# Feeding the row gathers from the persistent index tables instead of a per-group index ring, and the bookkeeping around that

A Trainium2 kernel in raw Bass, reviewed for correctness before it was run.

## The reference

~~~python
import numpy as np
import jax
import jax.numpy as jnp
def _softmax(x, axis=-1):
    return jax.nn.softmax(x, axis=axis)
def _gelu(x):
    return jax.nn.gelu(x, approximate=True)
def _silu(x):
    return jax.nn.silu(x)
def _sigmoid(x):
    return jax.nn.sigmoid(x)
def _layernorm(x, axis=-1, eps=1e-05):
    m = jnp.mean(x, axis=axis, keepdims=True)
    v = jnp.var(x, axis=axis, keepdims=True)
    return (x - m) / jnp.sqrt(v + eps)
def _scatter_add(tgt, idx, src, axis=0):
    return tgt.at[idx].add(src)
def _segment_sum(src, seg, n):
    return jax.ops.segment_sum(src, seg, n)
kernel_name = 'mk_gnn_preln_d2_gnn_r32_9a9099'
def setup_inputs(seed: int=0):
    np.random.seed(seed)
    _w = jnp.asarray
    def _rec_inputs():
        import jax
        import jax.numpy as jnp
        _gk = jax.random.key(seed)
        x = -0.0003713 + 1 * jax.random.normal(jax.random.fold_in(_gk, 1), (50000, 128), jnp.float32)
        _s = jax.random.randint(jax.random.fold_in(_gk, 2), (25000,), 0, 50000, jnp.int32)
        _d = jax.random.randint(jax.random.fold_in(_gk, 3), (25000,), 0, 50000, jnp.int32)
        _loop = jnp.arange(50000, dtype=jnp.int32)
        src = jnp.concatenate([_s, _d, _loop])
        dst = jnp.concatenate([_d, _s, _loop])
        _o = jnp.argsort(dst, stable=True)
        src = src[_o]
        dst = dst[_o]
        edge_attr_64 = -5.16925e-05 + 1.00005 * jax.random.normal(jax.random.fold_in(_gk, 11), (1650000, 64), jnp.float32)
        return (x, src, dst, edge_attr_64)
    x, src, dst, edge_attr_64 = _rec_inputs()
    def _L0_gnn_setup():
        import jax, jax.numpy as jnp
        import numpy as np
        N_NODES = 3125
        N_EDGES = 50000
        IN_CH = 128
        HID_CH = 128
        NEG_SLOPE = 0.01
        key = jax.random.key(seed)
        ks = jax.random.split(key, 8)
        scale_in = 1.0 / np.sqrt(IN_CH)
        scale_h = 1.0 / np.sqrt(HID_CH)
        return {'x': jax.random.normal(ks[0], (N_NODES, IN_CH), dtype=jnp.float32), 'edge_index': jax.random.randint(ks[1], (2, N_EDGES), 0, N_NODES, dtype=jnp.int64), 'Wl1': jax.random.normal(ks[2], (HID_CH, IN_CH), dtype=jnp.float32) * scale_in, 'bl1': jnp.zeros((HID_CH,), dtype=jnp.float32), 'Wr1': jax.random.normal(ks[3], (HID_CH, IN_CH), dtype=jnp.float32) * scale_in, 'Wlh': jax.random.normal(ks[4], (2, HID_CH, HID_CH), dtype=jnp.float32) * scale_h, 'blh': jnp.zeros((2, HID_CH), dtype=jnp.float32), 'Wrh': jax.random.normal(ks[5], (2, HID_CH, HID_CH), dtype=jnp.float32) * scale_h}
    _L0_gnn_all = _L0_gnn_setup()
    _L0_gnn_in = {k: v for k, v in _L0_gnn_all.items() if k in ('Wl1', 'bl1', 'Wr1', 'Wlh', 'blh', 'Wrh')}
    del _L0_gnn_all
    def _L1_gnn_setup():
        import jax, jax.numpy as jnp
        import numpy as np
        NEG_SLOPE = 0.2
        key = jax.random.key(seed)
        ks = jax.random.split(key, 10)
        N, E, D, ED = (3125, 50000, 128, 64)
        x = jax.random.normal(ks[0], (N, D), dtype=jnp.float32)
        edge_index = jax.random.randint(ks[1], (2, E), 0, N, dtype=jnp.int32)
        edge_attr = jax.random.normal(ks[2], (E, ED), dtype=jnp.float32)
        s = 1.0 / np.sqrt(D)
        W = jax.random.normal(ks[3], (D, D), dtype=jnp.float32) * s
        att_src = jax.random.normal(ks[4], (D,), dtype=jnp.float32) * s
        att_dst = jax.random.normal(ks[5], (D,), dtype=jnp.float32) * s
        bias = jnp.zeros((D,), dtype=jnp.float32)
        We = jax.random.normal(ks[6], (ED, D), dtype=jnp.float32) / np.sqrt(ED)
        be = jnp.zeros((D,), dtype=jnp.float32)
        return {'x': x, 'edge_index': edge_index, 'edge_attr': edge_attr, 'W': W, 'att_src': att_src, 'att_dst': att_dst, 'bias': bias, 'We': We, 'be': be}
    _L1_gnn_all = _L1_gnn_setup()
    _L1_gnn_in = {k: v for k, v in _L1_gnn_all.items() if k in ('W', 'att_src', 'att_dst', 'bias', 'We', 'be')}
    del _L1_gnn_all
    return {'x': x, 'src': src, 'dst': dst, 'edge_attr_64': edge_attr_64, 'L0_gnn_Wl1': _L0_gnn_in['Wl1'], 'L0_gnn_bl1': _L0_gnn_in['bl1'], 'L0_gnn_Wr1': _L0_gnn_in['Wr1'], 'L0_gnn_Wlh': _L0_gnn_in['Wlh'], 'L0_gnn_blh': _L0_gnn_in['blh'], 'L0_gnn_Wrh': _L0_gnn_in['Wrh'], 'L1_gnn_W': _L1_gnn_in['W'], 'L1_gnn_att_src': _L1_gnn_in['att_src'], 'L1_gnn_att_dst': _L1_gnn_in['att_dst'], 'L1_gnn_bias': _L1_gnn_in['bias'], 'L1_gnn_We': _L1_gnn_in['We'], 'L1_gnn_be': _L1_gnn_in['be']}
def reference(x, src, dst, edge_attr_64, L0_gnn_Wl1, L0_gnn_bl1, L0_gnn_Wr1, L0_gnn_Wlh, L0_gnn_blh, L0_gnn_Wrh, L1_gnn_W, L1_gnn_att_src, L1_gnn_att_dst, L1_gnn_bias, L1_gnn_We, L1_gnn_be):
    import jax
    import jax.numpy as jnp
    def _L0_gnn_ref(x, edge_index, Wl1, bl1, Wr1, Wlh, blh, Wrh):
        import jax, jax.numpy as jnp
        import numpy as np
        N_NODES = 3125
        N_EDGES = 50000
        IN_CH = 128
        HID_CH = 128
        NEG_SLOPE = 0.01
        N = x.shape[0]
        src = edge_index[0]
        dst = edge_index[1]
        deg = jax.ops.segment_sum(jnp.ones_like(dst, dtype=x.dtype), dst, num_segments=N)
        inv_deg = (1.0 / jnp.maximum(deg, 1.0))[:, None]
        def sage_conv(h, Wl, b, Wr):
            agg = jax.ops.segment_sum(h[src], dst, num_segments=N) * inv_deg
            return agg @ Wl.T + b + h @ Wr.T
        h = jax.nn.leaky_relu(sage_conv(x, Wl1, bl1, Wr1), NEG_SLOPE)
        for i in range(Wlh.shape[0]):
            h = jax.nn.leaky_relu(sage_conv(h, Wlh[i], blh[i], Wrh[i]), NEG_SLOPE)
        return h
    def _L1_gnn_ref(x, edge_index, edge_attr, W, att_src, att_dst, bias, We, be):
        import jax, jax.numpy as jnp
        import numpy as np
        NEG_SLOPE = 0.2
        N = x.shape[0]
        edge_feat = edge_attr @ We + be
        h = x @ W
        loop = jnp.arange(N, dtype=edge_index.dtype)
        src = jnp.concatenate([edge_index[0], loop])
        dst = jnp.concatenate([edge_index[1], loop])
        a_s = h @ att_src
        a_d = h @ att_dst
        e = jax.nn.leaky_relu(a_s[src] + a_d[dst], NEG_SLOPE)
        seg_max = jax.ops.segment_max(e, dst, num_segments=N)
        e = jnp.exp(e - seg_max[dst])
        denom = jax.ops.segment_sum(e, dst, num_segments=N)
        alpha = e / (denom[dst] + 1e-16)
        out = jax.ops.segment_sum(h[src] * alpha[:, None], dst, num_segments=N)
        return out + bias
    edge_index = jnp.stack([src, dst])
    h = jnp.maximum(_layernorm(x, axis=-1), 0.0)
    x = x + _L0_gnn_ref(h, edge_index, L0_gnn_Wl1, L0_gnn_bl1, L0_gnn_Wr1, L0_gnn_Wlh, L0_gnn_blh, L0_gnn_Wrh)
    h = jnp.maximum(_layernorm(x, axis=-1), 0.0)
    x = x + _L1_gnn_ref(h, edge_index, edge_attr_64, L1_gnn_W, L1_gnn_att_src, L1_gnn_att_dst, L1_gnn_bias, L1_gnn_We, L1_gnn_be)
    return x
_drawn_inputs = setup_inputs
def setup_inputs(seed=0):
    import zlib
    import numpy as np
    out = dict(_drawn_inputs(seed))
    spreads = {'L0_gnn_bl1': (0.0, 0.1),
     'L0_gnn_blh': (0.0, 0.1),
     'L1_gnn_bias': (0.0, 0.1),
     'L1_gnn_be': (0.0, 0.1)}
    factors = {'L1_gnn_att_dst': 3.175}
    for name, (base, spread) in spreads.items():
        noise = np.random.default_rng([zlib.crc32(name.encode()), seed]).standard_normal(out[name].shape)
        drawn = base * np.exp(spread * noise) if base else spread * noise
        out[name] = jnp.asarray(drawn.astype(out[name].dtype))
    for name, factor in factors.items():
        out[name] = (out[name] * factor).astype(out[name].dtype)
    return out
~~~

## The kernel before

This version passed the check below.

Parts that the change does not touch are left out, as marked.

~~~python
import concourse.bass as bass
from concourse import mybir
from contextlib import ExitStack
F32 = mybir.dt.float32
BF16 = mybir.dt.bfloat16
I32 = mybir.dt.int32
ALU = mybir.AluOpType
ACT = mybir.ActivationFunctionType
AX = mybir.AxisListType
P = 128
N = 50000
E = 100000
D = 128
TILE = 2 * P
NG = -(-N // TILE)
NPAD = NG * TILE
TAIL = N - (NG - 1) * TILE
BEYOND = 1 << 20
NW = 3
SG = 4
NSG = NG // SG
SW = 2 * SG + 1
NWIN = NSG * SW
CH = 5
RUN = CH * P
BAND = [0, 0, 1, 1, 1]
HALF = NG // 2
UNROLL = 12
WRING = UNROLL // SG * SW
MRING = SW
RING = 4
DEEP = 12
GRING = UNROLL // SG
NRING = 6
NT = -(-N // P)
NE = -(-E // P)
TAIL_T = N - (NT - 1) * P
NAT_P, NAT = 125, 800
CW = 132
FAR = float(1 << 18)
NOWHERE = -1000.0
BIG = 2.0 ** 126
CUT = 2.0 ** 100
LAYERS = 3
EP = (E // (RUN + 1) + 2) * (RUN + 1)
class Step:
# ... lines 47 to 63 left out
    def at(self, d):
        return Step(self.i, self.off + d)
    def uses(self, ring):
        return self.off // ring if self.i is None else (UNROLL // ring) * self.i + self.off // ring
def steps(eng, late, body):
    for t in range(NG + late):
        body(Step(None, t))
def ahead(s, d):
    return [s.at(k) for k in range(d + 1)] if s.i is None and s.t == 0 else [s.at(d)]
def in_phase(q):
    return NG // DEEP + (q < NG % DEEP)
def gathered(q):
    return NW if q % SG == 0 else NW - 1
def columns(n):
# ... lines 78 to 96 left out
def build(nc, x, src, dst, wl1, bl1, wr1, wlh, blh, wrh, w_gat, att_s, att_d, bias, out):
    ctx = ExitStack()
    with ctx:
        def sb(name, shape, dt=F32):
            return ctx.enter_context(nc.sbuf_tensor(name, shape, dt))
        def sem(name):
            return ctx.enter_context(nc.semaphore(name))
        tab = [nc.dram_tensor(f"tab{i}", [2 * NPAD, D], F32).ap() for i in range(2)]
        gen_h = nc.dram_tensor("gen_h", [NT * P, CW], F32).ap()
        gen_s = nc.dram_tensor("gen_s", [NT * P, CW], F32).ap()
        edges = [nc.dram_tensor(f"edges{i}", [EP], I32).ap() for i in range(2)]
        tab_c = nc.dram_tensor("tab_c", [NPAD, CW], F32).ap()
        x1_d = nc.dram_tensor("x1_d", [NPAD, D], F32).ap()
        ident = sb("ident", [P, P])
        ones = sb("ones", [P, P])
        iota_i = sb("iota_i", [P, RUN], I32)
        iota = sb("iota", [P, RUN])
        iota_c = sb("iota_c", [P, NW * P], BF16)
        iota_b = sb("iota_b", [P, TILE], BF16)
        part_i = sb("part_i", [P, 2], I32)
        part = sb("part", [P, 2])
        thr = sb("thr", [P, 2])
# ... lines 119 to 124 left out
        b_bc = sb("b_bc", [P, LAYERS + 1, D])
        d_nat = sb("d_nat", [NAT_P, NAT], I32)
        d_nxt = sb("d_nxt", [NAT_P, NAT], I32)
        s_nat = sb("s_nat", [NAT_P, NAT], I32)
        cmp_n = sb("cmp_n", [NAT_P, NAT])
        cmp_m = sb("cmp_m", [NAT_P, NAT])
        first = sb("first", [NAT_P, P])
        pad = sb("pad", [2, (EP - E) // 2], I32)
        row_d = sb("row_d", [HALF, 2, NAT], I32)
        row_i = sb("row_i", [HALF, 2], I32)
        row_c = sb("row_c", [HALF, 2])
        in_row = sb("in_row", [HALF, 2])
        e_first = sb("e_first", [HALF, 2])
        start_i = sb("start_i", [HALF, 2], I32)
        run_s = sb("run_s", [HALF, 2, RUN + 1], I32)
        run_d = sb("run_d", [HALF, 2, RUN + 1], I32)
        w_a = sb("w_a", [HALF, RUN])
        w_b = sb("w_b", [HALF, RUN])
        w_valid = [cmp_m[0:HALF, 0:RUN], cmp_n[0:HALF, 0:RUN]]
        w_int = sb("w_int", [HALF, 2, RUN], I32)
        qty = sb("qty", [HALF, 4, RUN])
        extra = sb("extra", [HALF, 1])
        half_n = sb("half_n", [HALF, 4])
        over = sb("over", [HALF, 4])
        lead = sb("lead", [HALF, 5])
        zero4 = sb("zero4", [HALF, 4])
        odd_i = sb("odd_i", [HALF, 1], I32)
        even = sb("even", [HALF, 1])
        carry = sb("carry", [HALF, 1])
        shift_m = sb("shift_m", [HALF, HALF])
        off_h = sb("off_h", [HALF, 2, 2])
        step_h = sb("step_h", [HALF, 2])
        stat = sb("stat", [P, 8])
        stat_sb = sb("stat_sb", [1, 8])
        flag_f = sb("flag_f", [1, 8])
        flag = sb("flag", [1, 1], I32)
        place = sb("place", [P, NG, CH])
        vals = sb("vals", [P, NG, CH, 4], BF16)
        cmask = sb("cmask", [P, 2, CH, TILE], BF16)
        placed = sb("placed", [P, NWIN, 4])
        idx = sb("idx", [P, NWIN], I32)
        dcol = sb("dcol", [P, NWIN])
        empty = sb("empty", [P, NWIN])
        ibuf = sb("ibuf", [P, GRING, SW], I32)
        rows = sb("rows", [P, WRING, CW])
        sage = sb("sage", [P, 26 * D * 2])
        own = sage[:, 0:2048].rearrange("p (r j d) -> p r j d", r=RING, j=2)
        xin = sb("xin", [P, RING, 2, D])
        mask = sb("mask", [P, MRING, TILE])
        gu = sage[:, 2048:4096].rearrange("p (r j d) -> p r j d", r=RING, j=2)
        h = sage[:, 4096:4608].rearrange("p (b d) -> p b d", b=2)
        h_t = sage[:, 4608:5120].rearrange("p (b d) -> p b d", b=2)
        act = sage[:, 5120:5376].rearrange("p (j d) -> p j d", j=2)
        zed = sage[:, 5376:5632].rearrange("p (j d) -> p j d", j=2)
        x1 = sage[:, 5632:6144].rearrange("p (b j d) -> p b j d", b=2, j=2)
        x1b = sage[:, 6144:6656].rearrange("p (b j d) -> p b j d", b=2, j=2)
        early = gu[0:HALF, :, :, :].rearrange("p r j d -> p (r j d)")
        w_hi = early[:, 0:RUN]
        w_d = early[:, RUN:3 * RUN].rearrange("p (q e) -> p q e", q=2)
        cnt = sb("cnt", [P, 2])
        inv = sb("inv", [P, NG, 2])
        bst = sb("bst", [P, 2, 6])
        mv = sb("mv", [P, 2, 2, 2])
        std = sb("std", [P, 2, 2])
        rstd = sb("rstd", [P, 2, 2])
        nmr = sb("nmr", [P, 2, 2])
        own_c = sb("own_c", [P, DEEP, 2, CW])
        cut = sb("cut", [P, WRING, TILE], BF16)
        prob = sage[:, 0:2304].rearrange("p (w n) -> p w n", w=SW)
        node_of = sage[:, 2304:3840].bitcast(BF16).rearrange("p (r e) -> p r e", r=NRING)
        x1c = sage[:, 3840:5376].rearrange("p (r j d) -> p r j d", r=NRING, j=2)
# ... lines 196 to 206 left out
        pself = sb("pself", [P, 2 * SG])
        pself_2 = sb("pself_2", [P, GRING, 2 * SG])
        edge_v = sb("edge_v", [P, SW, 2])
        ez = sb("ez", [P, SW])
        el = sb("el", [P, SW])
        ed = sb("ed", [P, GRING, SW])
        dsum = sb("dsum", [P, 2])
        rden = sb("rden", [P, 2])
        low = sb("low", [P, P])
        se = sb("se", [P, 2], I32)
        g_row = sb("g_row", [P, CW])
        g_dst = sb("g_dst", [P, CW])
# ... lines 219 to 226 left out
        g1 = sb("g1", [P, 8])
        w_idx = sb("w_idx", [P, 1], I32)
        g_x = sb("g_x", [P, D])
        g_x1 = sb("g_x1", [P, D])
        g_x1b = sb("g_x1b", [P, D])
        g_h = sb("g_h", [P, D])
        g_t = sb("g_t", [P, 2 * P])
        g_st = sb("g_st", [P, 6])
        g_mv = sb("g_mv", [P, 2])
        g_out = sb("g_out", [P, D])
        bank = [ctx.enter_context(nc.psum_tensor(f"bank{i}", [P, 512], F32)) for i in range(8)]
        ps_agg = [bank[0], bank[1]]
        ps_t = [bank[2], bank[3]]
        ps_g = [bank[4], bank[5]]
        ps_u = [bank[6], bank[7]]
        ps_place = [bank[0], bank[1], bank[0]]
        ps_z = [bank[0], bank[1]]
        ps_e = bank[2]
        ps_o = bank[4:8]
        def pair(bk, w=D, stride=D):
            return bk[:, 0:2 * stride].rearrange("p (j w) -> p j w", j=2)[:, :, 0:w]
        names = ("const_g const_v prep_v prep_p prep_ld nat_ld nxt_ld wt_ld row_ld run_ld "
                 "wt_ps wt_cp first_ps idx_g cm_done pl_ps pl_cp prep_end "
                 "x_ld0 x_ld1 x_ld2 x_ld3 own_ld0 own_ld1 own_ld2 own_ld3 ibuf_cp mask_done agg_done cnt_v inv_v "
                 "z_v h_v ln_v ln_a rs_v nmr_v h_a tr_done ht_cp dense_done g_cp u_cp st0 st1 st2 "
                 "st3 x1_v x1b_v stx0 stx1 "
                 "one_v turn cl0 cl1 cl2 cl3 cl4 cl5 cl6 cl7 cl8 cl9 cl10 cl11 cx0 cx1 cx2 cx3 cx4 cx5 cut_v sc_a zm_done "
                 "mx_v mt_a ad_a fs_v pf_a br_done hs_v pr_a t1_v "
                 "pv_done res_v cd_v bn_v out0 out1 zrow flag_v flag_ps wg_cp flag_rdy "
                 "ge_ld0 ge_rows0 ge_st0 ge_ld1 ge_rows1 ge_st1 ge_ld2 ge_rows2 ge_st2 ge_ld3 ge_rows3 ge_st3 "
                 "gn_ld0 gn_st0 gn_ld1 gn_st1 gn_ld2 gn_st2 gn_ld3 gn_st3 gn_ld4 gn_st4 ge_v ge_a ge_m gn_v gn_a "
                 "gn_m low_g edge_st prep_seq turn_v turn_s chain_v chain_ps shift_g").split()
        S = {n: sem(n) for n in names}
        row_ld = [sem(f"row_ld{q}") for q in range(DEEP)]
        def rows_there(eng, g, ph):
            eng.wait_ge(row_ld[g.q], 16 * gathered(g.q) * ((ph - 1) * in_phase(g.q) + g.uses(DEEP) + 1))
        block = ctx.enter_context(nc.Block())
        def tab_rows(t, p):
            return tab[p][bass.ds(t * (2 * TILE), 2 * TILE), :].rearrange("(j p r) d -> p j (r d)", j=2, r=2)
        def node_rows(a, t):
            return a[bass.ds(t * TILE, TILE), :].rearrange("(j p) d -> p j d", j=2)
        def sync_program(eng):
            wt = S["wt_ld"]
            eng.dma_start(w_raw[:, 0, :], wl1).then_inc(wt, 16)
            eng.dma_start(w_raw[:, 1, :], wr1).then_inc(wt, 16)
# ... lines 272 to 297 left out
        def fast_sync(eng):
# ... lines 299 to 308 left out
            def phase0(s):
                for g in ahead(s, 2):
                    if g.there:
                        wait(eng, S["h_a"], g.t - RING + 1)
# ... lines 313 to 349 left out
            def phase_c(s):
                for g in ahead(s, 4):
                    if g.there:
                        wait(eng, S["res_v"], g.t - DEEP + 1)
                        eng.dma_start(own_c[:, g.q, :, :], node_rows(tab_c, g.t)).then_inc(S[f"cl{g.q}"], 16)
                g = s.at(-3)
# ... lines 356 to 368 left out
        def gpsimd_program(eng):
# ... lines 370 to 396 left out
            for q in range(2):
                eng.indirect_dma_start(out=row_d[:, q, :], out_offset=None,
                                       in_=dst.rearrange("(p a) -> p a", a=NAT),
                                       in_offset=bass.IndirectOffsetOnAxis(ap=row_i[:, q:q + 1], axis=0)
                                       ).then_inc(S["row_ld"], 16)
            eng.wait_ge(S["prep_v"], 2)
            eng.wait_ge(S["edge_st"], 64)
            view = [a.rearrange("(p a) -> p a", a=RUN + 1) for a in edges]
            for q in range(2):
                for a, to in zip(view, (run_s, run_d)):
                    eng.indirect_dma_start(out=to[:, q, :], out_offset=None, in_=a,
                                           in_offset=bass.IndirectOffsetOnAxis(ap=start_i[:, q:q + 1], axis=1)
                                           ).then_inc(S["run_ld"], 16)
            eng.wait_ge(S["flag_rdy"], 1)
            ok = eng.value_load(flag[0:1, 0:1], min_val=0, max_val=1)
            with eng.If(ok):
                fast_gpsimd(eng)
            with eng.Else():
                general_gpsimd(eng)
        def fast_gpsimd(eng):
            eng.wait_ge(S["zrow"], 2)
            for ph in range(1, LAYERS + 2):
                ka = (ph - 1) * NG
                for r in range(RING):
                    eng.wait_ge(S[f"st{r}"], 16 * (ph * NG // RING))
                table = tab[(ph - 1) % 2] if ph <= LAYERS else tab_c
                width = D if ph <= LAYERS else CW
                last = 2 * NPAD - 1 if ph <= LAYERS else NPAD - 1
                def gathers(s):
                    if not s.there:
                        return
                    eng.wait_ge(S["ibuf_cp"], (ph - 1) * NSG + s.uses(SG) + 1)
                    if ph <= LAYERS:
                        wait(eng, S["agg_done"], ka + s.t - DEEP + 2)
                    else:
                        wait(eng, S["pv_done"], s.t - DEEP + 2)
                    if s.i is not None:
                        eng.sem_inc(S["turn"], 1)
                    for w in s.new:
                        eng.indirect_dma_start(out=rows[:, s.win[w], 0:width], out_offset=None, in_=table,
                                               in_offset=bass.IndirectOffsetOnAxis(
                                                   ap=ibuf[:, s.g, 2 * s.k + w:2 * s.k + w + 1], axis=0),
                                               bounds_check=last, oob_is_err=False
                                               ).then_inc(row_ld[s.q], 16)
                if ph == LAYERS + 1:
                    eng.wait_ge(S["agg_done"], LAYERS * NG)
                steps(eng, 0, gathers)
        def scalar_program(eng):
            for n in range(7):
                eng.wait_ge(S["wt_ps"], n + 1)
                to = wcat[:, n // 2, (n % 2) * D:(n % 2 + 1) * D] if n < 6 else w_t[:, :]
                eng.activation(to, bank[n][:, 0:P], ACT.Copy).then_inc(S["wt_cp"], 1)
            eng.activation(wg[:, 0:D], w_raw[:, 6, :], ACT.Copy).then_inc(S["wt_cp"], 1)
            eng.wait_ge(S["wt_ps"], 8)
            eng.activation(wg[:, D:D + 2], bank[0][:, 0:2], ACT.Copy).then_inc(S["wg_cp"], 1)
            for q in range(2):
                for k in range(4):
                    n = 4 * q + k
                    eng.wait_ge(S["prep_p"], n + 1)
                    view = bank[n % 4 + 2][:, 0:CH * HALF].rearrange("p (c t) -> p t c", c=CH)
                    to = place[:, :, :].rearrange("p (t u) c -> p t u c", u=2)[:, :, q, :] if k == 0 else \
                        vals[:, :, :, k - 1].rearrange("p (t u) c -> p t u c", u=2)[:, :, q, :]
                    eng.activation(to, view, ACT.Copy).then_inc(S["pl_cp"], 1)
            eng.wait_ge(S["flag_rdy"], 1)
            ok = eng.value_load(flag[0:1, 0:1], min_val=0, max_val=1)
# ... lines 462 to 465 left out
        def fast_scalar(eng):
# ... lines 467 to 469 left out
            def norm(g, k, kb, tile, at):
                eng.wait_ge(S["nmr_v"], k + 1)
                wait(eng, S["tr_done"], kb + g.t - 1)
                for j in range(2):
                    a = eng.activation(h[:, g.b, j * D:(j + 1) * D], tile[:, at, j, :], ACT.Relu,
                                       bias=nmr[:, g.b, j:j + 1], scale=rstd[:, g.b, j:j + 1])
                a.then_inc(S["h_a"], 1)
            def ht_copy(g, kb):
                eng.wait_ge(S["tr_done"], kb + g.t + 1)
                wait(eng, S["dense_done"], kb + g.t - 1)
                eng.activation(h_t[:, g.b, :], ps_t[g.b][:, 0:2 * P], ACT.Copy).then_inc(S["ht_cp"], 1)
            def g_copy(g, kb, width=D):
                eng.wait_ge(S["dense_done"], kb + g.t + 1)
                wait(eng, S[f"st{g.r}"], 16 * (kb // RING + g.uses(RING)))
                eng.activation(gu[:, g.r, :, 0:width], pair(ps_g[g.b], width, TILE), ACT.Copy).then_inc(S["g_cp"], 1)
            def phase0(s):
                if s.at(-1).there:
                    norm_scale(s.at(-1), s.t - 1)
                if s.at(-2).there:
                    norm(s.at(-2), s.t - 2, 0, xin, s.at(-2).r)
                if s.at(-3).there:
                    ht_copy(s.at(-3), 0)
                if s.at(-4).there:
                    g_copy(s.at(-4), 0)
                o = s.at(-2)
                if o.there and o.k == SG - 1:
                    eng.wait_ge(S["pl_ps"], o.t + 1)
                    eng.activation(placed[:, bass.ds(o.w - 2 * o.k, SW), 0:3],
                                   ps_place[o.g][:, 0:SW * 4].rearrange("p (w v) -> p w v", v=4)[:, :, 0:3],
                                   ACT.Copy).then_inc(S["prep_end"], 1)
            steps(eng, 4, phase0)
            def idx_copy(g, ph):
                for n in range(SG):
                    f = g.at(n)
                    wait(eng, row_ld[f.q], 16 * gathered(f.q) * ((ph - 1) * in_phase(f.q) + f.uses(DEEP)))
                eng.activation(ibuf[:, g.g, :], idx[:, bass.ds(g.w, SW)], ACT.Copy,
                               scale=1.0 if ph <= LAYERS else 0.5).then_inc(S["ibuf_cp"], 1)
            eng.wait_ge(S["idx_g"], 1)
            for ph in range(1, LAYERS + 1):
                kb = ph * NG
                def phase(s):
                    if ph == LAYERS and s.at(-2).there:
                        norm(s.at(-2), NG + s.t - 2, kb, x1, s.b)
                    if ph == LAYERS and s.at(-3).there:
                        ht_copy(s.at(-3), kb)
                    o = s.at(-3 if ph < LAYERS else -5)
                    if o.there:
                        g_copy(o, kb, D if ph < LAYERS else D + 2)
                    for g in ahead(s, 8):
                        if g.there and g.k == 0:
                            idx_copy(g, ph)
                    if ph < LAYERS and s.at(-1).there:
                        ht_copy(s.at(-1), kb)
                    if ph == LAYERS and s.at(-1).there:
                        norm_scale(s.at(-1), NG + s.t - 1)
                steps(eng, 5 if ph == LAYERS else 3, phase)
            def phase_c(s):
                for g in ahead(s, 8):
                    if g.there and g.k == 0:
                        idx_copy(g, LAYERS + 1)
                if s.there:
                    eng.wait_ge(S["cut_v"], s.t + 1)
                    rows_there(eng, s, LAYERS + 1)
                    wait(eng, S["zm_done"], s.t - 2)
                    for w in s.new:
                        a, b = columns(2 * s.k + w)
                        m = eng.activation(score[:, 2 * s.k + w, a:b], cut[:, s.win[w], a:b], ACT.Identity,
                                           bias=rows[:, s.win[w], D:D + 1])
                    m.then_inc(S["sc_a"], 1)
                o = s.at(-1)
                if o.there:
                    eng.wait_ge(S["mx_v"], o.t + 1)
                    wait(eng, S["br_done"], o.uses(SG) - 1)
                    eng.activation(node_of[:, o.n, :], ps_z[o.b][:, :], ACT.Identity, scale=1.0 / CUT,
                                   bias=ones[:, 0:1]).then_inc(S["mt_a"], 1)
                    if s.k == 0:
                        eng.wait_ge(S["fs_v"], 10 * o.uses(SG) + 5)
                        eng.activation(pself[:, :], dself[:, :], ACT.Exp).then_inc(S["pf_a"], 1)
                o = s.at(-5)
                if o.there:
                    eng.wait_ge(S["hs_v"], 4 * o.uses(SG) + 4)
                    wait(eng, S["pv_done"], o.t - 2)
                    for w in o.new:
# ... lines 553 to 589 left out
        def fast_tensor(eng):
            eng.wait_ge(S["pl_cp"], 8)
            def placing(s):
                eng.wait_ge(S["cm_done"], s.t + 1)
                if s.k == 0:
                    wait(eng, S["prep_end"], s.uses(SG) - (s.g > 0))
                to = ps_place[s.g]
                for w in range(NW):
                    cs = [c for c in range(CH) if w - BAND[c] in (0, 1)]
                    at = 4 * (2 * s.k + w)
                    for c in cs:
                        a = (w - BAND[c]) * P
                        m = eng.matmul(to[:, at:at + 3], cmask[:, s.b, c, a:a + P],
                                       vals[:, bass.ds(s.t, 1), c, 0:3].rearrange("p t v -> p (t v)"),
                                       start=(c == cs[0] and (w > 0 or s.k == 0)),
                                       stop=(c == cs[-1] and (w < NW - 1 or s.k == SG - 1)))
# ... lines 606 to 632 left out
            for ph in range(1, LAYERS + 1):
                kb = ph * NG
                ka = (ph - 1) * NG
                def phase(s):
                    if s.there:
                        eng.wait_ge(S["mask_done"], ka + s.t + 1)
                        wait(eng, S["z_v"], ka + s.t - 1)
                        rows_there(eng, s, ph)
                        for w, j, m0 in ((0, 0, 0), (1, 0, 1), (1, 1, 2), (2, 1, 3)):
# ... lines 642 to 645 left out
                            if m0 == 1:
                                eng.wait_ge(S[f"own_ld{s.r}"], 16 * (ka // RING + s.uses(RING) + 1))
                            if m0 % 2:
                                m = eng.matmul(ps_agg[s.b][:, j * TILE:j * TILE + D], ident[:, :],
                                               own[:, s.r, j, 0:D], start=False, stop=True)
                        m.then_inc(S["agg_done"], 1)
                    if ph < LAYERS:
                        if s.at(-1).there:
# ... lines 654 to 664 left out
            def phase_c(s):
# ... lines 666 to 684 left out
                if o.there and s.k == 0:
                    eng.wait_ge(S["mt_a"], o.t + 1)
                    eng.wait_ge(S["fs_v"], 10 * o.uses(SG) + 10)
                    wait(eng, S["hs_v"], 4 * o.uses(SG))
                    for w in range(SW):
                        for h in (w - 1, w):
# ... lines 691 to 698 left out
        def vector_program(eng):
# ... lines 700 to 740 left out
            eng.sem_inc(S["prep_v"], 1)
            eng.wait_ge(S["row_ld"], 32)
            for q in range(2):
                op(eng.tensor_scalar(cmp_n[0:HALF, :], row_d[:, q, :], thr[0:HALF, q:q + 1], None, ALU.is_lt))
# ... lines 745 to 823 left out
        def fast_vector(eng, op):
            eng.wait_ge(S["pl_cp"], 8)
            def place_mask(s):
                wait(eng, S["pl_ps"], s.t - 1)
                for c in range(CH):
                    m = eng.tensor_scalar(cmask[:, s.b, c, :], iota_c[:, BAND[c] * P:BAND[c] * P + TILE],
                                          place[:, bass.ds(s.t, 1), c:c + 1].rearrange("p t c -> p (t c)"),
                                          None, ALU.is_equal)
                m.then_inc(S["cm_done"], 1)
# ... lines 833 to 837 left out
            def stats_end(g, k):
# ... lines 839 to 843 left out
                m.then_inc(S["ln_v"], 1)
            def scale(g, k):
                eng.wait_ge(S["ln_a"], k + 1)
                wait(eng, S["h_a"], k - 1)
# ... lines 848 to 852 left out
            def u_copy(g, kb, layer):
                eng.wait_ge(S["dense_done"], kb + g.t + 1)
                wait(eng, S[f"st{g.r}"], 16 * (kb // RING + g.uses(RING)))
                eng.tensor_tensor(gu[:, g.r, :, D:2 * D], pair(ps_u[g.b], D, TILE),
                                  b_bc[:, layer, :].unsqueeze(1).to_broadcast([P, 2, D]), ALU.add
                                  ).then_inc(S["u_cp"], 1)
            def phase0(s):
                if s.there:
                    eng.wait_ge(S[f"x_ld{s.r}"], 16 * (s.uses(RING) + 1))
                    stats(s, s.t, xin, s.r)
                if s.at(-1).there:
                    scale(s.at(-1), s.t - 1)
                if s.at(-4).there:
                    u_copy(s.at(-4), 0, 0)
                if s.at(-1).there:
                    shift(s.at(-1), s.t - 1)
                if s.there:
                    place_mask(s)
                    stats_end(s, s.t)
            steps(eng, 4, phase0)
            eng.wait_ge(S["prep_end"], NSG)
            pv = placed[:, :, :]
            idx_f = idx[:, :]
            dc_f = dcol[:, :]
            op(eng.tensor_scalar(dc_f, pv[:, :, 2], -1.0, None, ALU.add))
            op(eng.tensor_scalar(empty[:, :], dc_f, 0.0, FAR, ALU.is_lt, ALU.mult))
            op(eng.scalar_tensor_tensor(empty[:, :], pv[:, :, 1], 2.0, empty[:, :], ALU.mult, ALU.add))
            op(eng.scalar_tensor_tensor(idx_f, pv[:, :, 0], 512.0, empty[:, :], ALU.mult, ALU.add))
            eng.sem_inc(S["idx_g"], 1)
            def masks(g, to, io, done, w, value):
                if w not in g.new:
                    return
                a, b = columns(2 * g.k + w)
                node = dcol[:, bass.ds(g.w + w, 1)]
                if value is None:
                    m = eng.tensor_scalar(to[:, g.win[w] % MRING, a:b], io[:, a:b], node, None, ALU.is_equal)
                else:
                    m = eng.tensor_scalar(to[:, g.win[w], a:b], io[:, a:b], node, value, ALU.not_equal, ALU.mult)
                if w == NW - 1:
                    m.then_inc(S[done], 1)
            for ph in range(1, LAYERS + 1):
                ka = (ph - 1) * NG
                kb = ph * NG
                if ph == LAYERS:
                    for r in range(RING):
                        eng.wait_ge(S[f"st{r}"], 16 * (ph * NG // RING))
                    eng.memset(gu[:, :, :, D + 2:CW], 1.0).then_inc(S["one_v"], 1)
                def phase(s):
                    def mask_part(w):
                        g = s.at(1)
                        if g.there:
                            if w == 0:
                                wait(eng, S["agg_done"], ka + g.t - 1)
                            masks(g, mask, iota, "mask_done", w, None)
                    if s.i is None and s.t == 0:
                        for w in range(NW):
                            masks(s, mask, iota, "mask_done", w, None)
                    if ph < LAYERS and s.at(-3).there:
                        u_copy(s.at(-3), kb, ph)
                    k = ka + s.t
                    if s.there:
                        eng.wait_ge(S["agg_done"], k + 1)
                        acc_ps = pair(ps_agg[s.b], D + 1, TILE)
                        if ph == 1:
                            eng.tensor_scalar(cnt[:, :], acc_ps[:, :, D], 1.0, None, ALU.add).then_inc(S["cnt_v"], 1)
                    if s.there:
                        mask_part(0)
                        inv_t = inv[:, bass.ds(s.t, 1), :].rearrange("p t j -> p (t j)")
                        if ph == 1:
                            eng.wait_ge(S["cnt_v"], k + 1)
                            eng.reciprocal(inv_t, cnt[:, :]).then_inc(S["inv_v"], 1)
                        mask_part(1)
                        mask_part(2)
                        if ph == 1:
                            eng.wait_ge(S["inv_v"], k + 1)
                        wait(eng, S["h_v"], k)
                        for j in range(2):
                            m = eng.scalar_tensor_tensor(zed[:, j, :], acc_ps[:, j, 0:D], inv_t[:, j:j + 1],
                                                         own[:, s.r, j, D:2 * D], ALU.mult, ALU.add)
                        m.then_inc(S["z_v"], 1)
                    if ph == LAYERS and s.at(-1).there:
                        eng.wait_ge(S["x1_v"], s.t)
                        stats(s.at(-1), NG + s.t - 1, x1, s.at(-1).b)
                    if s.there:
# ... lines 937 to 942 left out
                        eng.scalar_tensor_tensor(to, zed[:, :, :], 0.01, zed[:, :, :], ALU.mult, ALU.max
                                                 ).then_inc(S["h_v"], 1)
                    if ph == LAYERS and s.at(-1).there:
                        stats_end(s.at(-1), NG + s.t - 1)
                    if ph == LAYERS:
                        if s.there:
                            eng.wait_ge(S["h_v"], k + 1)
                            eng.wait_ge(S[f"x_ld{s.r}"], 16 * (NG // RING + s.uses(RING) + 1))
                            wait(eng, S["h_a"], NG + s.t - 1)
                            eng.tensor_tensor(x1[:, s.b, :, :], act[:, :, :], xin[:, s.r, :, :], ALU.add
                                              ).then_inc(S["x1_v"], 1)
                        o = s.at(-1)
                        if o.there:
                            scale(o, NG + o.t)
                            wait(eng, S[f"stx{o.b}"], 16 * o.uses(2))
                            eng.tensor_tensor(x1b[:, o.b, :, :], x1[:, o.b, :, :],
                                              b_bc[:, LAYERS, :].unsqueeze(1).to_broadcast([P, 2, D]), ALU.add
# ... lines 960 to 962 left out
            def phase_c(s):
                def cut_part(g, w):
                    if g.there:
                        if w == 0:
                            wait(eng, S["pr_a"], g.t - DEEP + 2)
                        masks(g, cut, iota_b, "cut_v", w, -CUT)
                if s.i is None and s.t == 0:
# ... lines 970 to 974 left out
                if front:
                    for n in range(SG):
                        f = s.at(n - SG)
                        eng.wait_ge(S[f"cl{f.q}"], 16 * (f.uses(DEEP) + 1))
                    q0 = s.at(-SG).q
                    oc = own_c[:, q0:q0 + SG, :, :].rearrange("p r j c -> p (r j) c")
                    base = 10 * o.uses(SG)
                    fs = S["fs_v"]
                    wait(eng, S["br_done"], o.uses(SG))
                    eng.wait_ge(S["mx_v"], o.t + 1)
                    eng.tensor_tensor(top[:, :], mx[:, :], oc[:, :, D], ALU.max).then_inc(fs, 1)
                    wait(eng, S["pf_a"], o.uses(SG))
                    eng.tensor_tensor(zs[:, 1, :], oc[:, :, D], oc[:, :, D + 1], ALU.add)
                    eng.tensor_copy(adm[:, :, 0], oc[:, :, D + 1])
# ... lines 989 to 1006 left out
                if r.there:
                    eng.wait_ge(S["pv_done"], r.t + 1)
                    if r.k == 0:
                        eng.wait_ge(S["fs_v"], 10 * r.uses(SG) + 10)
                    eng.scalar_tensor_tensor(dsum[:, :], pair(ps_r, D + 3, TILE)[:, :, D + 2], 1e-16,
                                             pself_2[:, r.g, 2 * r.k:2 * r.k + 2], ALU.add, ALU.add
# ... lines 1013 to 1029 left out
                if front:
                    eng.wait_ge(fs, base + 8)
                    eng.tensor_tensor(adm_b[:, :, :, 2], adm_r[:, :, :], adm_b[:, :, :, 1], ALU.subtract
                                      ).then_inc(fs, 1)
                    eng.wait_ge(S["pf_a"], o.uses(SG) + 1)
                    eng.tensor_scalar(pself_2[:, o.g, :], pself[:, :], 2.0, None, ALU.mult).then_inc(fs, 1)
                b = s.at(-2)
# ... lines 1037 to 1039 left out
                if back:
                    at = 4 * b.uses(SG)
                    w0 = b.win[0] - 2 * b.k
                    eng.wait_ge(S["br_done"], b.uses(SG) + 1)
                    eng.tensor_reduce(edge_v[:, :, :].rearrange("p w v -> p (w v)"),
                                      pse.rearrange("p (a k) -> p a k", k=3), AX.X, ALU.add).then_inc(hs, 1)
# ... lines 1046 to 1049 left out
                if back:
                    eng.wait_ge(hs, at + 1)
                    eng.tensor_tensor(ez[:, :], rows[:, w0:w0 + SW, D], edge_v[:, :, 0], ALU.add).then_inc(hs, 1)
                if r.there:
                    eng.wait_ge(S["cd_v"], 2 * r.t + 2)
                    eng.wait_ge(S["t1_v"], r.t + 1)
                    eng.wait_ge(S[f"cx{r.n}"], 16 * (r.uses(NRING) + 1))
                    wait(eng, S[f"out{r.b}"], 16 * r.uses(2))
                    m = eng.scalar_tensor_tensor(res[:, r.b, 0, :], part_o[:, 0, :], rden[:, 0:1],
                                                 x1c[:, r.n, 0, :], ALU.mult, ALU.add)
# ... lines 1060 to 1066 left out
                if back:
                    eng.wait_ge(hs, at + 3)
                    wait(eng, S["pr_a"], b.t - DEEP + 1)
                    eng.tensor_tensor(ed[:, b.g, :], el[:, :], edge_v[:, :, 1], ALU.subtract).then_inc(hs, 1)
            steps(eng, 7, phase_c)
        NODE_V, NODE_M, NODE_A = (4, 5, 5, 12, 12), (0, 2, 2, 4, 0), (2, 1, 1, 4, 1)
# ... lines 1073 to 1150 left out
        def general_scalar(eng):
            v_base = m_base = 0
            for ph in range(LAYERS + 2):
                vn = NODE_V[ph]
                mn = NODE_M[ph]
                if ph == LAYERS + 1:
                    with eng.Fori(0, NE) as i:
# ... lines 1158 to 1161 left out
                        eng.wait_ge(S["ge_m"], i * 4 + (2 * NE * LAYERS + 3))
                        eng.activation(wide[:, :], bank[2][:, 0:P], ACT.Copy).then_inc(S["ge_a"], 1)
                def body(t, n):
                    def a(ins):
# ... lines 1166 to 1359 left out
_INS = ['x', 'src', 'dst', 'L0_gnn_Wl1', 'L0_gnn_bl1', 'L0_gnn_Wr1', 'L0_gnn_Wlh', 'L0_gnn_blh', 'L0_gnn_Wrh',
        'L1_gnn_W', 'L1_gnn_att_src', 'L1_gnn_att_dst', 'L1_gnn_bias']
def kernel(**inputs):
# ... lines 1363 to 1368 left out
    for name in _INS:
        a = _np.ascontiguousarray(inputs[name])
        arrays[f"in_{name}"] = a
        args.append(nc.dram_tensor(f"in_{name}", a.shape, _mybir.dt.from_np(a.dtype), kind="ExternalInput").ap())
    args.append(nc.dram_tensor("out_0", (N, D), _mybir.dt.float32, kind="ExternalOutput").ap())
# ... lines 1374 to 1376 left out
~~~

## The change

All steps are unrolled, so a gather can name its own column of the index table and no longer needs a small ring with fixed addresses. The change drops `ibuf`, the ScalarE copies that refilled it and the semaphore `ibuf_cp`. The three SAGE phases read `idx` directly. The attention phase reads a second table, `idx_c`, which VectorE computes once with stride 256 in place of the halving copy, using the spent `place` buffer as scratch.

~~~diff
--- before.py
+++ after.py
@@ -164,9 +164,10 @@
         placed = sb("placed", [P, NWIN, 4])
         idx = sb("idx", [P, NWIN], I32)
         dcol = sb("dcol", [P, NWIN])
         empty = sb("empty", [P, NWIN])
-        ibuf = sb("ibuf", [P, GRING, SW], I32)
+        empty_c = place[:, :, :].rearrange("p t c -> p (t c)")[:, 0:NWIN]
+        idx_c = sb("idx_c", [P, NWIN], I32)
         rows = sb("rows", [P, WRING, CW])
         sage = sb("sage", [P, 26 * D * 2])
         own = sage[:, 0:2048].rearrange("p (r j d) -> p r j d", r=RING, j=2)
         xin = sb("xin", [P, RING, 2, D])
@@ -246,9 +247,9 @@
         def pair(bk, w=D, stride=D):
             return bk[:, 0:2 * stride].rearrange("p (j w) -> p j w", j=2)[:, :, 0:w]
         names = ("const_g const_v prep_v prep_p prep_ld nat_ld nxt_ld wt_ld row_ld run_ld "
                  "wt_ps wt_cp first_ps idx_g cm_done pl_ps pl_cp prep_end "
-                 "x_ld0 x_ld1 x_ld2 x_ld3 own_ld0 own_ld1 own_ld2 own_ld3 ibuf_cp mask_done agg_done cnt_v inv_v "
+                 "x_ld0 x_ld1 x_ld2 x_ld3 own_ld0 own_ld1 own_ld2 own_ld3  mask_done agg_done cnt_v inv_v "
                  "z_v h_v ln_v ln_a rs_v nmr_v h_a tr_done ht_cp dense_done g_cp u_cp st0 st1 st2 "
                  "st3 x1_v x1b_v stx0 stx1 "
                  "one_v turn cl0 cl1 cl2 cl3 cl4 cl5 cl6 cl7 cl8 cl9 cl10 cl11 cx0 cx1 cx2 cx3 cx4 cx5 cut_v sc_a zm_done "
                  "mx_v mt_a ad_a fs_v pf_a br_done hs_v pr_a t1_v "
@@ -419,14 +420,14 @@
                 ka = (ph - 1) * NG
                 for r in range(RING):
                     eng.wait_ge(S[f"st{r}"], 16 * (ph * NG // RING))
                 table = tab[(ph - 1) % 2] if ph <= LAYERS else tab_c
+                source = idx if ph <= LAYERS else idx_c
                 width = D if ph <= LAYERS else CW
                 last = 2 * NPAD - 1 if ph <= LAYERS else NPAD - 1
                 def gathers(s):
                     if not s.there:
                         return
-                    eng.wait_ge(S["ibuf_cp"], (ph - 1) * NSG + s.uses(SG) + 1)
                     if ph <= LAYERS:
                         wait(eng, S["agg_done"], ka + s.t - DEEP + 2)
                     else:
                         wait(eng, S["pv_done"], s.t - DEEP + 2)
@@ -434,9 +435,9 @@
                         eng.sem_inc(S["turn"], 1)
                     for w in s.new:
                         eng.indirect_dma_start(out=rows[:, s.win[w], 0:width], out_offset=None, in_=table,
                                                in_offset=bass.IndirectOffsetOnAxis(
-                                                   ap=ibuf[:, s.g, 2 * s.k + w:2 * s.k + w + 1], axis=0),
+                                                   ap=source[:, s.w + w:s.w + w + 1], axis=0),
                                                bounds_check=last, oob_is_err=False
                                                ).then_inc(row_ld[s.q], 16)
                 if ph == LAYERS + 1:
                     eng.wait_ge(S["agg_done"], LAYERS * NG)
@@ -497,15 +498,8 @@
                     eng.activation(placed[:, bass.ds(o.w - 2 * o.k, SW), 0:3],
                                    ps_place[o.g][:, 0:SW * 4].rearrange("p (w v) -> p w v", v=4)[:, :, 0:3],
                                    ACT.Copy).then_inc(S["prep_end"], 1)
             steps(eng, 4, phase0)
-            def idx_copy(g, ph):
-                for n in range(SG):
-                    f = g.at(n)
-                    wait(eng, row_ld[f.q], 16 * gathered(f.q) * ((ph - 1) * in_phase(f.q) + f.uses(DEEP)))
-                eng.activation(ibuf[:, g.g, :], idx[:, bass.ds(g.w, SW)], ACT.Copy,
-                               scale=1.0 if ph <= LAYERS else 0.5).then_inc(S["ibuf_cp"], 1)
-            eng.wait_ge(S["idx_g"], 1)
             for ph in range(1, LAYERS + 1):
                 kb = ph * NG
                 def phase(s):
                     if ph == LAYERS and s.at(-2).there:
@@ -514,20 +508,14 @@
                         ht_copy(s.at(-3), kb)
                     o = s.at(-3 if ph < LAYERS else -5)
                     if o.there:
                         g_copy(o, kb, D if ph < LAYERS else D + 2)
-                    for g in ahead(s, 8):
-                        if g.there and g.k == 0:
-                            idx_copy(g, ph)
                     if ph < LAYERS and s.at(-1).there:
                         ht_copy(s.at(-1), kb)
                     if ph == LAYERS and s.at(-1).there:
                         norm_scale(s.at(-1), NG + s.t - 1)
                 steps(eng, 5 if ph == LAYERS else 3, phase)
             def phase_c(s):
-                for g in ahead(s, 8):
-                    if g.there and g.k == 0:
-                        idx_copy(g, LAYERS + 1)
                 if s.there:
                     eng.wait_ge(S["cut_v"], s.t + 1)
                     rows_there(eng, s, LAYERS + 1)
                     wait(eng, S["zm_done"], s.t - 2)
@@ -873,10 +861,13 @@
             eng.wait_ge(S["prep_end"], NSG)
             pv = placed[:, :, :]
             idx_f = idx[:, :]
             dc_f = dcol[:, :]
+            place_c = empty_c[:, :]
             op(eng.tensor_scalar(dc_f, pv[:, :, 2], -1.0, None, ALU.add))
             op(eng.tensor_scalar(empty[:, :], dc_f, 0.0, FAR, ALU.is_lt, ALU.mult))
+            op(eng.tensor_tensor(place_c, pv[:, :, 1], empty[:, :], ALU.add))
+            op(eng.scalar_tensor_tensor(idx_c[:, :], pv[:, :, 0], 256.0, place_c, ALU.mult, ALU.add))
             op(eng.scalar_tensor_tensor(empty[:, :], pv[:, :, 1], 2.0, empty[:, :], ALU.mult, ALU.add))
             op(eng.scalar_tensor_tensor(idx_f, pv[:, :, 0], 512.0, empty[:, :], ALU.mult, ALU.add))
             eng.sem_inc(S["idx_g"], 1)
             def masks(g, to, io, done, w, value):
~~~

## The check

The check is the build for the chip, then a run in the instruction-level simulator with its race detector on. The run must end, and the outputs must be finite and agree with the reference within bounds. The ways it can end:

A. it passes
B. a data race: two accesses to the same memory (SBUF, PSUM or DRAM) that nothing orders, a PSUM bank conflict among them
C. a semaphore race: a wait that different increments can meet, or an increment or clear that is not ordered with a wait and can change what the wait sees
D. deadlock or hang: instructions wait on each other for ever, whether the build finds the cycle, the simulator stops, or the run times out
E. NaN or inf turns up in an output or on the way
F. wrong values: finite, but they differ from the reference by more than the check allows
G. a read of memory that was never written or still holds another tile's data, or an access out of bounds
H. the build refuses the kernel: no space, an operand or instruction that the hardware rules do not allow, or a check of the builder such as low-precision accumulation
I. the chip stops the program with an error

## The review, before the run

**Ordering of `idx` (highest risk).** VectorE is the only writer of `idx`. The write is `op(eng.scalar_tensor_tensor(idx_f, pv[:, :, 0], 512.0, ...))`, followed by `eng.sem_inc(S["idx_g"], 1)`. The reader is now the GpSimd queue, through `ap=source[:, s.w + w:s.w + w + 1]`.

Before the change the chain was `idx_g` → ScalarE `idx_copy` → `ibuf_cp` → gather. The diff deletes both `eng.wait_ge(S["idx_g"], 1)` on ScalarE and the `ibuf_cp` wait on GpSimd. No wait on `idx_g` is added to `fast_gpsimd`, which is printed in full.

The waits left in `fast_gpsimd` before the first gather of phase 1 are these:
- `zrow >= 2`. No increment of it appears on VectorE between the phase 0 steps and the index arithmetic, or after it.
- `st{r} >= 16 * (1 * 196 // 4) = 784`. This covers the phase 0 stores, the last of which needs `g_cp` and `u_cp` of tile 195. VectorE issues that `u_copy` in step 199, the last one of `steps(eng, 4, phase0)`. The index arithmetic comes after it in program order, so `u_cp` says nothing about `idx`.
- `wait(eng, S["agg_done"], ka + s.t - DEEP + 2)`, which is `t - 10`. For t = 0..10 the threshold is zero or less. Only from t = 11 does it pass through `mask_done`, and so through VectorE work later than `idx`.

The gathers of steps 0 to 10 therefore read `idx` with nothing ordering them after its write.

Timing does not hide this. After the last `u_copy`, VectorE runs six chained ops on 441 columns, roughly 0.6 µs each, and `idx` is the last. The Trainium skill's DMA page puts the fixed cost of a DMA near 2 µs, so the last store can complete before those 3 to 4 µs are over. A gather may then read unwritten indices. With `oob_is_err=False`, out-of-range indices raise no error; the unordered pair is the likely first report.

**Ordering of `idx_c`.** Phase C first waits `agg_done >= LAYERS * NG`. That depends on `mask_done` from VectorE, issued after the index ops. Safe.

**`place` reused as scratch.** ScalarE wrote it before `pl_cp` reached 8. Its only visible later readers are VectorE's own `place_mask` ops, whose `cm_done` feeds the placing matmuls and then `prep_end`. VectorE waits `prep_end >= NSG` first. It uses 441 of 980 columns. Safe.

**Reuse of `rows`.** The ring holds 27 windows, which is 12 steps. A gather at step t waits until step t-11 has aggregated, or has `pv_done`, so losing the `ibuf_cp` wait frees no live window. Phase starts still wait on all stores, and phase C on all aggregations. Safe.

**Semaphores.** `row_ld[q]` gets the same increments. Within a phase, the next use of a slot comes 12 steps later, behind `agg_done` or `pv_done`, and only the ScalarE waits in `idx_copy` are gone. `idx_g` is left with no visible waiter, which cannot hang. Every `ibuf_cp` wait and increment shown is removed together.

**Values.** `idx` is still 512a + 2b and `idx_c` is 256a + b, exact in fp32. Empty slots give 262144, beyond both 100351 and 50175, so they are dropped as before. `empty` is read for `place_c` before it is overwritten.

**Build.** `steps` only creates `Step(None, t)`, so `s.w + w` is a plain integer and the slice is static. `idx_c` adds 1764 bytes per partition against 108 freed. SBUF looks well filled, around 200 KiB by a rough count with some allocations not shown, against the 208 KiB or so usable on the SBUF skill page. This is a smaller doubt.

**Least trusted place:** the start of phase 1 in `fast_gpsimd`, where a gather reads `idx` with no wait on `idx_g`.

Chances: A 7%, B 76%, C 2%, D 1%, E 2%, F 3%, G 5%, H 4%, I 0%.

Forecast: B

## The result

The version failed with a data race.

~~~text
RaceCondition: Single-core race (core 0)
READ(idx) without proper synchronization with prior op WRITE(idx) which is DVE instruction #2485, but this READ is only synchronized with DVE instructions through #2479.
Prior Instruction I-46171 : DVE TensorScalarPtr wait:S[prep_seq]>=126 out=[dt.int32@idx_set:[[441, 128], [1, 441]]] in=[dt.float32@placed_set:[[1764, 128], [4, 441]], 512, dt.float32@empty_set:[[441, 128], [1, 441]]] op0=AluOpType.mult reverse0=False op1=AluOpType.add reverse1=False apply_transpose=False is_tensor_scalar_addr=False is_scalar_tensor_tensor=True is_tensor_tensor_scan=False negate_second_output=False  update:S[prep_seq]++1
Current Instruction I-6029 :  PL DMACopy out=[dt.float32@rows_set:[[3564, 128], [1, 128]]] in=[dt.float32@tab0_set:[[128, 100352], [1, 128]], dt.int32@idx_set:[[441, 128], [1, 1]], R[Pool_val_100351_6027]] queue=qPoolDynamic mode=Copy oob_is_err=False cce_op=AluOpType.bypass single_packet=False ant_dge_precooked=False  update:S[row_ld0]+=16
~~~

## The repair

A later version passed the same check. Against the failing version:

~~~diff
--- before.py
+++ after.py
@@ -410,18 +410,19 @@
                                            ).then_inc(S["run_ld"], 16)
             eng.wait_ge(S["flag_rdy"], 1)
             ok = eng.value_load(flag[0:1, 0:1], min_val=0, max_val=1)
             with eng.If(ok):
                 fast_gpsimd(eng)
             with eng.Else():
                 general_gpsimd(eng)
         def fast_gpsimd(eng):
             eng.wait_ge(S["zrow"], 2)
+            eng.wait_ge(S["idx_g"], 1)
             for ph in range(1, LAYERS + 2):
                 ka = (ph - 1) * NG
                 for r in range(RING):
                     eng.wait_ge(S[f"st{r}"], 16 * (ph * NG // RING))
                 table = tab[(ph - 1) % 2] if ph <= LAYERS else tab_c
                 source = idx if ph <= LAYERS else idx_c
                 width = D if ph <= LAYERS else CW
                 last = 2 * NPAD - 1 if ph <= LAYERS else NPAD - 1
                 def gathers(s):
@@ -862,20 +863,20 @@
             pv = placed[:, :, :]
             idx_f = idx[:, :]
             dc_f = dcol[:, :]
             place_c = empty_c[:, :]
             op(eng.tensor_scalar(dc_f, pv[:, :, 2], -1.0, None, ALU.add))
             op(eng.tensor_scalar(empty[:, :], dc_f, 0.0, FAR, ALU.is_lt, ALU.mult))
             op(eng.tensor_tensor(place_c, pv[:, :, 1], empty[:, :], ALU.add))
             op(eng.scalar_tensor_tensor(idx_c[:, :], pv[:, :, 0], 256.0, place_c, ALU.mult, ALU.add))
             op(eng.scalar_tensor_tensor(empty[:, :], pv[:, :, 1], 2.0, empty[:, :], ALU.mult, ALU.add))
-            op(eng.scalar_tensor_tensor(idx_f, pv[:, :, 0], 512.0, empty[:, :], ALU.mult, ALU.add))
-            eng.sem_inc(S["idx_g"], 1)
+            eng.scalar_tensor_tensor(idx_f, pv[:, :, 0], 512.0, empty[:, :], ALU.mult, ALU.add
+                                     ).then_inc(S["idx_g"], 1)
             def masks(g, to, io, done, w, value):
                 if w not in g.new:
                     return
                 a, b = columns(2 * g.k + w)
                 node = dcol[:, bass.ds(g.w + w, 1)]
                 if value is None:
                     m = eng.tensor_scalar(to[:, g.win[w] % MRING, a:b], io[:, a:b], node, None, ALU.is_equal)
                 else:
                     m = eng.tensor_scalar(to[:, g.win[w], a:b], io[:, a:b], node, value, ALU.not_equal, ALU.mult)
~~~

## Which parts matter

Each of these was run through the same check:

- only the part of the repair at lines 419 to 419 (from `for ph in range(1, LAYERS + 2):`) of the failing version: passed the check
- only the part of the repair at lines 871 to 872 (from `op(eng.scalar_tensor_tensor(idx_f, pv[:, :, 0], 512.0, empty[:, :], AL`) of the failing version: failed with a data race, as before

## Why

The failing version removes the path that ordered VectorE's write of `idx` before the first row gathers, which now read it directly, and puts nothing in its place.

Before the change the order passed through ScalarE. VectorE wrote `idx` and did `eng.sem_inc(S["idx_g"], 1)`. ScalarE waited at `eng.wait_ge(S["idx_g"], 1)`, copied the indices into `ibuf` and incremented `ibuf_cp`. GpSimd waited on `ibuf_cp` and gathered with indices from `ibuf`.

The change deletes the ScalarE wait, the copies, `ibuf_cp` and its wait in `gathers`. It also makes GpSimd the direct reader through `ap=source[:, s.w + w:s.w + w + 1]`. It gives GpSimd no wait on `idx_g`, so that increment is left with no visible waiter.

The waits left in `fast_gpsimd` before phase 1 gathers do not replace the path:

- `zrow` and the four `st{r}` waits cover work up to the end of phase 0. VectorE's last phase 0 instruction is the `u_copy` of tile 195, in step 199. The index arithmetic follows it in program order.
- `wait(eng, S["agg_done"], ka + s.t - DEEP + 2)` has threshold `t - 10` in phase 1. It is zero or less for steps 0 to 10. From step 11 it passes through `mask_done`, and so through VectorE work issued after the index arithmetic.

The message agrees. The prior write is the `TensorScalarPtr` with constant 512 into `idx`, DVE #2485, while the read is ordered only through #2479. The new block has six operations, and `idx` is the sixth. If they are numbered consecutively they are #2480 to #2485, and #2479 is the instruction just before the block, which fits that `u_copy`. The numbering itself is not shown.

The reading instruction gathers 128 columns from `tab0` with bound 100351, which is 2 × 50176 − 1, and increments `row_ld0`. Both phase 1 and phase 3 use `tab[0]`. Only phase 1 has unordered steps, and among steps 0 to 10 only step 0 has ring position 0, taking `q` as the step modulo 12. The message does not say which of that step's windows is meant.

The repair line that matters is `eng.wait_ge(S["idx_g"], 1)` at the top of `fast_gpsimd`. Run alone, it passed. With the increment as the full repair has it, it is a real ordering and not a way to silence the check: GpSimd now holds every gather in `fast_gpsimd` until VectorE has signalled `idx_g`. One wait is enough because `idx` and `idx_c` are each written once, and `idx_c` is written earlier in the same sequence.

The other part attaches the increment to the `idx` operation with `.then_inc(S["idx_g"], 1)` and takes that operation out of `op`. Run alone, it failed with a data race as before, because the gathers still had no wait on `idx_g`. It is not needed to pass the check.

The evidence does not settle whether that part makes the signal safer on a chip. That depends on whether `op` waits for its instruction to complete: a separate increment that the sequencer performs can fire while an earlier engine write is still in flight, whereas an increment attached to the engine instruction fires on its completion. The definition of `op` is left out above. The runs also do not show whether the gather actually received wrong indices, since the report concerns missing order.

## On a chip

Yes, it could do harm: a gather issued before the write lands would take stale indices, and could then fetch wrong rows, or silently skip rows because of `oob_is_err=False`, and give wrong sums; if VectorE finishes first, the result is right. That the order is missing rests on the code and on the Trainium skill's architecture page, which says the engines run in parallel and synchronize only through semaphores. How often a chip would lose this race is not shown.

## The review in hindsight

The forecast was right in letter and in cause. The deciding step was to write out the old chain, `idx_g` → ScalarE `idx_copy` → `ibuf_cp` → gather. The review then asked which remaining wait of the new reader carried any of it.

It did not stop at the missing wait. It tested each survivor in `fast_gpsimd`: the `st{r}` waits end at a `u_copy` that precedes the index arithmetic, and the `agg_done` threshold `t - 10` asks for nothing until step 11. That confined the hole to steps 0 to 10 of phase 1, and the reported gather falls there. The same method cleared `idx_c`, because phase C first waits on `agg_done`. The wait on `idx_g` in the repair covers `idx_c` as well, so the passing runs do not test that clearing by itself.

The claim that the last stores depend on `g_cp` and `u_cp` was an inference about lines left out above. The message's "only synchronized with DVE instructions through #2479" supports it. The SBUF space doubt did not matter: the build got as far as the race check, and the repaired version passed.

## What to carry to other kernels

When a staging copy between a producer and a consumer is removed, list every semaphore wait the middle engine performed and, for each, find a new owner or show that it is no longer needed, as with the `row_ld` waits that only guarded `ibuf`. Here the copy's engine held the only visible wait on `idx_g`, and moving that one wait to the new reader was enough to pass the check. A semaphore that is still incremented but no longer waited on is worth tracing. Work out run-ahead thresholds such as `t - DEEP + 2` for the first trips, where they are zero or negative and order nothing.
